# A change to a kernel

A Trainium2 kernel in Tile for eight cores. Each change is traced through the code before it is run; then its result is given, and at the end why.

## The inputs

From the reference program:

~~~python
kernel_name = 'mk_conv_seq_d1_conv_nhwc64_3f3014'
_drawn_inputs = setup_float32
def setup_float32(seed: int = 0):
    np.random.seed(seed)
    _w = jnp.asarray
    def _rec_inputs():
        import jax
        import jax.numpy as jnp
        _gk = jax.random.key(0)
        x = -8.161e-05 + 0.9999 * jax.random.normal(jax.random.fold_in(_gk, 1), (8, 512, 207, 64), jnp.float32)
        return x
    x = _rec_inputs()
    def _L0_conv_setup():
        import jax, jax.numpy as jnp
        import numpy as np
        from jax import lax
        _DEC_LO = np.array([-0.010597401784997278, 0.032883011666982945, 0.030841381835986965, -0.18703481171888114, -0.02798376941698385, 0.6308807679295904, 0.7148465705525415, 0.23037781330885523], dtype=np.float32)
        _DEC_HI = np.array([-0.23037781330885523, 0.7148465705525415, -0.6308807679295904, -0.02798376941698385, 0.18703481171888114, 0.030841381835986965, -0.032883011666982945, -0.010597401784997278], dtype=np.float32)
        _L = 8
        _LEVEL = 3
        _ANA_K = jnp.asarray(np.stack([_DEC_LO[::-1].copy(), _DEC_HI[::-1].copy()]))[:, None, :]
        _SYN_K = jnp.asarray(np.stack([_DEC_LO, _DEC_HI]))[None, :, :]
        def _dwt(sig):
            out = lax.conv_general_dilated(sig[:, None, :], _ANA_K, (2,), [(_L - 2, _L - 1)], dimension_numbers=('NCH', 'OIH', 'NCH'))
            return (out[:, 0], out[:, 1])
        def _idwt(ca, cd):
            lhs = jnp.stack([ca, cd], axis=1)
            out = lax.conv_general_dilated(lhs, _SYN_K, (1,), [(1, 1)], lhs_dilation=(2,), dimension_numbers=('NCH', 'OIH', 'NCH'))
            return out[:, 0]
        key = jax.random.key(0)
        ks = jax.random.split(key, 4)
        B, T, N, D = (8, 512, 207, 64)
        x = jax.random.normal(ks[0], (B, T, N, D), dtype=jnp.float32)
        component_weights = jax.random.normal(ks[1], (_LEVEL + 1, 1, 1, D, 1), dtype=jnp.float32) * 0.2
        proj_w = jax.random.normal(ks[2], (D, D), dtype=jnp.float32) * (1.0 / np.sqrt(D).astype(np.float32))
        proj_b = jax.random.normal(ks[3], (D,), dtype=jnp.float32) * 0.01
        return {'x': x, 'component_weights': component_weights, 'proj_w': proj_w, 'proj_b': proj_b}
    _L0_conv_all = _L0_conv_setup()
    _L0_conv_in = {k: v for k, v in _L0_conv_all.items() if k in ('component_weights', 'proj_w', 'proj_b', )}
    del _L0_conv_all
    return {
        "x": x,
        "L0_conv_component_weights": _L0_conv_in["component_weights"],
        "L0_conv_proj_w": _L0_conv_in["proj_w"],
        "L0_conv_proj_b": _L0_conv_in["proj_b"],
    }
def setup_float32(seed=0):
    import zlib
    import numpy as np
    out = dict(_drawn_inputs(seed))
    spreads = {}
    factors = {'L0_conv_proj_b': 4.73}
    for name, (base, spread) in spreads.items():
        noise = np.random.default_rng([zlib.crc32(name.encode()), seed]).standard_normal(out[name].shape)
        drawn = base * np.exp(spread * noise) if base else spread * noise
        out[name] = jnp.asarray(drawn.astype(out[name].dtype))
    for name, factor in factors.items():
        out[name] = (out[name] * factor).astype(out[name].dtype)
    return out
def setup_inputs():
    return {k: jnp.asarray(v).astype(jnp.bfloat16) for k, v in setup_float32(0).items()}
~~~

## The kernel

This version passes the check below.

~~~python
import numpy as np
import ml_dtypes
from concourse import mybir
import concourse.bass as bass
from concourse.libnrt import (
    PhysicalAddress,
    get_dma_mask_from_physical,
    logical_to_physical_core_id,
)
T, N, D, B = 512, 207, 64, 8
NC = 107
KT = 5
WIDTHS = (14, 14, 27, 52)
PAIRS = [(0, 0), (1, 0), (1, 1), (2, 1), (2, 2), (3, 2), (3, 3), (4, 3)]
BIAS_PAIRS = {(0, 0), (2, 1), (2, 2), (4, 3)}
G = 8
CW = G * D
N0 = 32
NB0 = 26
NS = 4
WORKERS = 7
ORDER = (1, 4, 5, 2, 3, 6, 7)
OPENING = [
    ("own", 0), (0, 1), (0, 4), (0, 2), (0, 5), (0, 3), (0, 6), (1, 1), (0, 7), (1, 4), (1, 5), (1, 2), ("own", 1),
    (1, 3), (1, 6), (1, 7), (2, 1), (2, 4), (2, 2), (2, 5), ("own", 2), (2, 3), (2, 6), (3, 1), (2, 7), (3, 4), (3, 5),
    ("own", 3), (3, 2), (3, 3), (3, 6), (3, 7),
]
def input_shard_spec():
    return {}
def _analysis(filt, n):
    m = (n + 13 - 8) // 2 + 1
    a = np.zeros((m, n))
    k = filt[::-1]
    for i in range(m):
        for j in range(8):
            t = 2 * i - 6 + j
            if 0 <= t < n:
                a[i, t] = k[j]
    return a
def _matrices():
    lo = np.array([-0.010597401784997278, 0.032883011666982945, 0.030841381835986965, -0.18703481171888114,
                   -0.02798376941698385, 0.6308807679295904, 0.7148465705525415, 0.23037781330885523], np.float32).astype(np.float64)
    hi = np.array([-0.23037781330885523, 0.7148465705525415, -0.6308807679295904, -0.02798376941698385,
                   0.18703481171888114, 0.030841381835986965, -0.032883011666982945, -0.010597401784997278], np.float32).astype(np.float64)
    l1, h1 = _analysis(lo, T), _analysis(hi, T)
    l2, h2 = _analysis(lo, l1.shape[0]), _analysis(hi, l1.shape[0])
    l3, h3 = _analysis(lo, l2.shape[0]), _analysis(hi, l2.shape[0])
    bands = [l3 @ l2 @ l1, h3 @ l2 @ l1, h2 @ l1, h1]
    a = np.zeros((KT, NC, T))
    off = 0
    for band, w in zip(bands, WIDTHS):
        for k, rows in enumerate(np.array_split(np.arange(band.shape[0]), KT)):
            a[k, off:off + len(rows)] = band[rows]
        off += w
    for k in range(KT):
        for j in range(4):
            assert (k, j) in PAIRS or not a[k, :, j * 128:(j + 1) * 128].any()
    ana = np.zeros((128, len(PAIRS), NC), np.float32)
    syn = np.zeros((NC + 1, len(PAIRS), 128), np.float32)
    for p, (k, j) in enumerate(PAIRS):
        blk = a[k, :, j * 128:(j + 1) * 128]
        ana[:, p, :] = blk.T
        syn[:NC, p, :] = blk
        if (k, j) in BIAS_PAIRS:
            syn[NC, p, :] = 1.0
    return ana.astype(ml_dtypes.bfloat16), syn.astype(ml_dtypes.bfloat16)
def _onehot():
    e = np.zeros((128, KT * NC), np.float32)
    for k in range(KT):
        off = k * NC
        for i, w in enumerate(WIDTHS):
            e[i, off:off + w] = 1.0
            off += w
    return e
def _spans(total, first):
    out, at = [], 0
    while at < total:
        g = first.pop(0) if first else G
        start = min(at, total - g)
        out.append((start, g, at - start))
        at = start + g
    return out
def _worker_chunks():
    return [(True, *c) for c in _spans(NB0, [4, 6])] + [(False, *c) for c in _spans(N, [])]
def _start(core):
    return core * 207 // 8
def _units(chunks):
    return [(0, (0, 1)), (0, (2, 3))] + [(c, (0, 1, 2, 3)) for c in range(1, len(chunks))]
def kernel(tc, ins, outs):
    nc = tc.nc
    bf, f32 = mybir.dt.bfloat16, mybir.dt.float32
    x, out = ins["x"], outs[0]
    cw, pw, pb = (ins["L0_conv_" + k][:] for k in ("component_weights", "proj_w", "proj_b"))
    ana_np, syn_np = _matrices()
    b16 = ml_dtypes.bfloat16
    ana_d = nc.inline_tensor(ana_np, name="ana_c")
    syn_d = nc.inline_tensor(syn_np, name="syn_c")
    misc_d = nc.inline_tensor(np.concatenate([np.eye(128), _onehot()], 1).astype(b16), name="misc_c")
    chunks = _worker_chunks()
    FIRST = sum(c[0] for c in chunks)
    units = _units(chunks)
    R = len(units)
    with (
        tc.sbuf_pool(name="const", bufs=1) as const,
        tc.sbuf_pool(name="slots", bufs=1) as slotp,
        tc.sbuf_pool(name="xin", bufs=6) as xp,
        tc.sbuf_pool(name="ct", bufs=2) as ctp,
        tc.sbuf_pool(name="yout", bufs=4) as yp,
        tc.psum_pool(name="ps1", bufs=2) as ps1p,
        tc.psum_pool(name="ps1b", bufs=1) as ps1bp,
        tc.psum_pool(name="ps2", bufs=2) as ps2p,
        tc.psum_pool(name="ps2b", bufs=1) as ps2bp,
        tc.psum_pool(name="ps3", bufs=2) as ps3p,
    ):
        ana = const.tile([128, len(PAIRS), NC], bf, name="ana")
        syn = const.tile([NC + 1, len(PAIRS), 128], bf, name="syn")
        misc = const.tile([128, 128 + KT * NC], bf, name="misc")
        eye, onehot = misc[:, :128], misc[0:4, 128:]
        pws = const.tile([64, 2, 64], bf, name="pws")
        cws = const.tile([4, 2, 64], bf, name="cws")
        zz = const.tile([128, CW], bf, name="zz")
        zz2 = const.tile([128, 8], bf, name="zz2")
        pblk = const.tile([128, 128], bf, name="pblk")
        scale = const.tile([128, KT, NC], f32, name="scale")
        cps = const.tile([NC + 1, 2, KT, CW], bf, name="cps")
        slots = [[slotp.tile([128, 4 * CW], bf, name=f"slot{w}_{s}") for s in range(NS)] for w in range(WORKERS)]
        with tc.manual_schedule():
            nc.vector.memset(zz[:], 0.0)
            warm = ps3p.tile([128, CW], f32, name="ps3")
            for i in range(8):
                nc.tensor.matmul(warm[:], lhsT=zz[:, :128], rhs=zz[:], start=True, stop=True)
            nc.scalar.dma_start(out=cws[:], in_=cw.rearrange("l a b d c -> (l a b) (d c)").unsqueeze(1).to_broadcast([4, 2, 64]))
            nc.scalar.dma_start(out=misc[:], in_=misc_d[:])
            nc.scalar.dma_start(out=ana[:], in_=ana_d[:])
            nc.scalar.dma_start(out=pws[:], in_=pw.unsqueeze(1).to_broadcast([64, 2, 64]))
            nc.scalar.dma_start(out=syn[:], in_=syn_d[:])
            pid = nc.partition_id()
            nc.gpsimd.dma_start(
                out=cps[NC:NC + 1, :, :, :].rearrange("p b k (g d) -> p (b k g) d", g=G),
                in_=pb.rearrange("(o d) -> o d", o=1).unsqueeze(1).to_broadcast([1, 2 * KT * G, D]),
            )
            nc.scalar.copy(zz2[:], zz[:, :8])
            nc.vector.memset(pblk[:], 0.0)
            sa = ps1p.tile([128, 4 * NC], f32, name="a1")
            sb = ps1bp.tile([128, NC], f32, name="b1")
            cw2 = cws[:].rearrange("p a d -> p (a d)")
            nc.tensor.matmul(sa[:], lhsT=cw2, rhs=onehot[:, :4 * NC], start=True, stop=True)
            nc.tensor.matmul(sb[:], lhsT=cw2, rhs=onehot[:, 4 * NC:], start=True, stop=True)
            nc.vector.tensor_copy(scale[:, 0:4, :], sa[:].rearrange("p (k c) -> p k c", k=4))
            nc.vector.tensor_copy(scale[:, 4, :], sb[:])
            pst = ps2p.tile([128, 64], f32, name="a2")
            nc.tensor.matmul(pst[:], lhsT=pws[:].rearrange("p a d -> p (a d)"), rhs=eye[0:64, 0:64], start=True, stop=True)
            nc.vector.tensor_copy(pblk[0:64, 0:64], pst[0:64, :])
            nc.vector.tensor_copy(pblk[64:128, 64:128], pst[64:128, :])
        count = [0]
        class Chunk:
            def __init__(self, xt, yflat, n):
                self.xt, self.cols, self.gs = xt, n * D, n // 2
                self.y = yflat.rearrange("p (j c) -> p j c", j=4)
                self.cp = cps[:, count[0] % 2]
                count[0] += 1
                self.ct = ctp.tile([128, 4, KT, NC], bf, name="ct")
                self.b1 = self.b2 = None
            def analyse(self, g):
                if self.b1 is None:
                    self.b1 = ps1bp.tile([128, 4, NC], f32, name="b1")
                a1 = ps1p.tile([128, 4, NC], f32, name="a1")
                for p, (k, j) in enumerate(PAIRS):
                    first = p == 0 or PAIRS[p - 1][0] != k
                    last = p == len(PAIRS) - 1 or PAIRS[p + 1][0] != k
                    dst = a1[:, k, :] if k < 4 else self.b1[:, g, :]
                    nc.tensor.matmul(dst, lhsT=self.xt[:, j, g * 128:(g + 1) * 128], rhs=ana[:, p, :], start=first, stop=last)
                nc.vector.tensor_tensor(out=self.ct[:, g, 0:4, :], in0=a1[:], in1=scale[:, 0:4, :], op=mybir.AluOpType.mult)
                nc.vector.tensor_tensor(out=self.ct[:, g, 4, :], in0=self.b1[:, g, :], in1=scale[:, 4, :], op=mybir.AluOpType.mult)
            def project(self, g):
                if self.b2 is None:
                    self.b2 = ps2bp.tile([NC, 4, 128], f32, name="b2")
                a2 = ps2p.tile([NC, 4, 128], f32, name="a2")
                for k in range(KT):
                    dst = a2[:, k, :] if k < 4 else self.b2[:, g, :]
                    nc.tensor.matmul(dst, lhsT=self.ct[:, g, k, :], rhs=pblk[:], start=True, stop=True)
                nc.scalar.copy(self.cp[0:NC, 0:4, g * 128:(g + 1) * 128], a2[:])
                if g == self.gs - 1:
                    nc.scalar.copy(self.cp[0:NC, 4, :self.cols].rearrange("p (g c) -> p g c", g=self.gs), self.b2[:, :self.gs, :])
            def synthesise(self):
                out = []
                for j in range(4):
                    a3 = ps3p.tile([128, CW], f32, name="ps3")
                    a3 = a3[:, :self.cols]
                    nc.tensor.matmul(a3, lhsT=eye, rhs=self.xt[:, j, :self.cols], start=True, stop=False)
                    mine = [p for p in range(len(PAIRS)) if PAIRS[p][1] == j]
                    for p in mine:
                        nc.tensor.matmul(a3, lhsT=syn[:, p, :], rhs=self.cp[:, PAIRS[p][0], :self.cols], start=False, stop=p == mine[-1])
                    out.append(nc.scalar.copy(self.y[:, j, :], a3) if j % 2 else nc.vector.tensor_copy(self.y[:, j, :], a3))
                return out
        def compute(xt, yflat, n):
            ch = Chunk(xt, yflat, n)
            for g in range(ch.gs):
                ch.analyse(g)
                ch.project(g)
            return ch.synthesise()
        def store(eng, b, n0, end, src, c0, js=(0, 1, 2, 3), n=None):
            n = n or end
            eng.dma_start(
                out=out[b, js[0] * 128:(js[-1] + 1) * 128, n0 + c0:n0 + end, :].rearrange("(j p) n d -> p j (n d)", p=128),
                in_=src.rearrange("p (j c) -> p j c", j=len(js))[:, :, c0 * D:end * D],
            )
        def load_chunk(c, after=None):
            b0, n0, n, _ = chunks[c]
            if b0:
                src = x[0, :, bass.ds(start + n0, n), :]
            else:
                src = x[bass.ds(pid, 1), :, n0:n0 + n, :].rearrange("o t n d -> (o t) n d")
            xt = xp.tile([128, 4, CW], bf, name="xt")
            load = nc.sync.dma_start(out=xt[:, :, :n * D], in_=src.rearrange("(j p) n d -> p j (n d)", p=128))
            if after is not None:
                for ins in after:
                    tc.add_manual_dep(load.ins, ins.ins.name, mybir.DependencyInfo(mybir.DependencyClass.Sync, mybir.DependencyReason.DATA),
                                      reason="keep the queue free for the sends")
            return xt
        start = (pid * 207) // 8
        xts = [load_chunk(c) for c in range(FIRST)]
        ys = [const.tile([128, 4 * chunks[c][2] * D], bf, name=f"y{c}") for c in range(FIRST)]
        done = []
        with tc.manual_schedule(engines={mybir.EngineType.PE, mybir.EngineType.Activation, mybir.EngineType.DVE}):
            chs = [Chunk(xts[0], ys[0][:], chunks[0][2])]
            chs[0].analyse(0)
            chs[0].analyse(1)
            for c in range(FIRST):
                ch = chs[c]
                for g in range(ch.gs):
                    if g >= 2:
                        ch.analyse(g)
                    ch.project(g)
                if c + 1 < FIRST:
                    chs.append(Chunk(xts[c + 1], ys[c + 1][:], chunks[c + 1][2]))
                    chs[-1].analyse(0)
                    chs[-1].analyse(1)
                done.append(ch.synthesise())
        nsem = WORKERS * NS + NS + 1
        with tc.collective(
            replica_groups=[list(range(8))],
            shared_outs=[s[:] for ws in slots for s in ws],
            sems=nsem,
        ) as cc:
            recv = [[cc.sems[w * NS + s] for s in range(NS)] for w in range(WORKERS)]
            credit = cc.sems[WORKERS * NS:WORKERS * NS + NS]
            hello = cc.sems[WORKERS * NS + NS]
            def rank_of(arm):
                return arm.logical % 8
            def phys_of(arm, rank):
                return logical_to_physical_core_id(arm.logical - arm.logical % 8 + rank, arm.node_id_4)
            engines_of = {w: (16 if w < 4 else 8) for w in range(1, 8)}
            with tc.If(pid == 0, preferred_fallthrough_block=False) as cmp, tc.manual_schedule(engines={mybir.EngineType.SP, mybir.EngineType.Pool}):
                def own(c):
                    _, n0, n, c0 = chunks[c]
                    last = c == FIRST - 1
                    store(nc.sync, 0, n0, n - (NB0 - _start(1) if last else 0), ys[c][:, :4 * n * D], c0, n=n)
                def take(i, w):
                    c, js = units[i]
                    b0, n0, n, c0 = chunks[c]
                    slot = slots[w - 1][i % NS]
                    cc.wait_inc(recv[w - 1][i % NS], engines_of[w], acquire=[slot[:]])
                    store(nc.sync, 0 if b0 else w, (_start(w) if b0 else 0) + n0, n, slot[:, :len(js) * n * D], c0, js)
                def credits(i):
                    if i + NS < R:
                        for arm in tc.SwitchCoreId([mybir.EngineType.Pool]):
                            if rank_of(arm) == 0:
                                for w in ORDER:
                                    pa = PhysicalAddress.from_phys(phys_of(arm, w), node_id=arm.node_id_4)
                                    mask = get_dma_mask_from_physical(arm.pa.phys, phys_of(arm, w))
                                    cc.remote_sem_update(credit[i % NS], pid=pa.pnc, routing_id=pa.rid,
                                                         dma_engine_mask=1 << (mask.bit_length() - 1),
                                                         release=[slots[w - 1][i % NS][:]])
                for step in OPENING:
                    own(step[1]) if step[0] == "own" else take(*step)
                for i in range(R):
                    if i >= NS:
                        for w in ORDER:
                            take(i, w)
                    credits(i)
                cc.wait_inc(hello, WORKERS, block_collective=True)
            with cmp.Else():
                for arm in tc.SwitchCoreId([mybir.EngineType.Pool]):
                    if rank_of(arm):
                        dst = phys_of(arm, 0)
                        pa = PhysicalAddress.from_phys(dst, node_id=arm.node_id_4)
                        mask = get_dma_mask_from_physical(arm.pa.phys, dst)
                        cc.remote_sem_update(hello, pid=pa.pnc, routing_id=pa.rid, dma_engine_mask=1 << (mask.bit_length() - 1))
                ahead = 3
                i = 0
                for c, (b0, n0, n, c0) in enumerate(chunks):
                    if c < FIRST:
                        y = ys[c]
                    else:
                        y = yp.tile([128, 4 * CW], bf, name="y")
                        done.append(compute(xts[c], y[:, :4 * n * D], n))
                    if FIRST <= c + ahead < len(chunks):
                        xts.append(load_chunk(c + ahead, done[c]))
                    while i < R and units[i][0] == c:
                        js = units[i][1]
                        s = i % NS
                        if i >= NS:
                            cc.wait_inc(credit[s], 1, block_collective=True)
                        for arm in tc.SwitchCoreId([mybir.EngineType.Pool]):
                            r = rank_of(arm)
                            if r:
                                dst = phys_of(arm, 0)
                                pa = PhysicalAddress.from_phys(dst, node_id=arm.node_id_4)
                                cc.remote_dma(slots[r - 1][s][:, :len(js) * n * D], y[:, js[0] * n * D:(js[-1] + 1) * n * D],
                                              remote_sem=recv[r - 1][s], pid=pa.pnc, routing_id=pa.rid,
                                              dma_engine_mask=get_dma_mask_from_physical(arm.pa.phys, dst))
                        i += 1
~~~

## The check

Each version is built for the chip and then run in the instruction-level simulator with its race detector on. The run must end, and the outputs must be finite and agree with the reference within bounds. A version can fail by a data race, a semaphore race, a deadlock, NaN or inf, wrong values, a read of memory that it has not written, or a refusal by the build. The simulator fills memory that was never written with NaN and refuses most reads of bytes that still belong to an earlier tile. Tile gives a tile its slot at its first write; tiles of one tag take their slots in the order in which the code first writes them, while other ready work may be reordered; a deadlock over slots is found when the kernel is built.

## Change 1, to the kernel above

~~~diff
--- before.py
+++ after.py
@@ -21,7 +21,8 @@
 WORKERS = 7
 ORDER = (1, 4, 5, 2, 3, 6, 7)
 OPENING = [
-    ("own", 0), (0, 1), (0, 4), (0, 2), (0, 5), (0, 3), (0, 6), (1, 1), (0, 7), (1, 4), (1, 5), (1, 2), ("own", 1),
+    ("own", 0, (0, 1)), (0, 1), ("own", 0, (2, 3)), (0, 4), (0, 2), (0, 5), (0, 3), (0, 6), (1, 1), (0, 7), (1, 4), (1, 5),
+    (1, 2), ("own", 1),
     (1, 3), (1, 6), (1, 7), (2, 1), (2, 4), (2, 2), (2, 5), ("own", 2), (2, 3), (2, 6), (3, 1), (2, 7), (3, 4), (3, 5),
     ("own", 3), (3, 2), (3, 3), (3, 6), (3, 7),
 ]
@@ -107,7 +108,7 @@
         tc.sbuf_pool(name="ct", bufs=2) as ctp,
         tc.sbuf_pool(name="yout", bufs=4) as yp,
         tc.psum_pool(name="ps1", bufs=2) as ps1p,
-        tc.psum_pool(name="ps1b", bufs=1) as ps1bp,
+        tc.psum_pool(name="ps1b", bufs=2) as ps1bp,
         tc.psum_pool(name="ps2", bufs=2) as ps2p,
         tc.psum_pool(name="ps2b", bufs=1) as ps2bp,
         tc.psum_pool(name="ps3", bufs=2) as ps3p,
@@ -127,7 +128,7 @@
         with tc.manual_schedule():
             nc.vector.memset(zz[:], 0.0)
             warm = ps3p.tile([128, CW], f32, name="ps3")
-            for i in range(8):
+            for _ in range(6):
                 nc.tensor.matmul(warm[:], lhsT=zz[:, :128], rhs=zz[:], start=True, stop=True)
             nc.scalar.dma_start(out=cws[:], in_=cw.rearrange("l a b d c -> (l a b) (d c)").unsqueeze(1).to_broadcast([4, 2, 64]))
             nc.scalar.dma_start(out=misc[:], in_=misc_d[:])
@@ -146,6 +147,8 @@
             cw2 = cws[:].rearrange("p a d -> p (a d)")
             nc.tensor.matmul(sa[:], lhsT=cw2, rhs=onehot[:, :4 * NC], start=True, stop=True)
             nc.tensor.matmul(sb[:], lhsT=cw2, rhs=onehot[:, 4 * NC:], start=True, stop=True)
+            for _ in range(2):
+                nc.tensor.matmul(warm[:], lhsT=zz[:, :128], rhs=zz[:], start=True, stop=True)
             nc.vector.tensor_copy(scale[:, 0:4, :], sa[:].rearrange("p (k c) -> p k c", k=4))
             nc.vector.tensor_copy(scale[:, 4, :], sb[:])
             pst = ps2p.tile([128, 64], f32, name="a2")
@@ -159,19 +162,20 @@
                 self.y = yflat.rearrange("p (j c) -> p j c", j=4)
                 self.cp = cps[:, count[0] % 2]
                 count[0] += 1
-                self.ct = ctp.tile([128, 4, KT, NC], bf, name="ct")
-                self.b1 = self.b2 = None
+                self.ct = None
+                self.b2 = None
             def analyse(self, g):
-                if self.b1 is None:
-                    self.b1 = ps1bp.tile([128, 4, NC], f32, name="b1")
+                b1 = ps1bp.tile([128, NC], f32, name="b1")
                 a1 = ps1p.tile([128, 4, NC], f32, name="a1")
                 for p, (k, j) in enumerate(PAIRS):
                     first = p == 0 or PAIRS[p - 1][0] != k
                     last = p == len(PAIRS) - 1 or PAIRS[p + 1][0] != k
-                    dst = a1[:, k, :] if k < 4 else self.b1[:, g, :]
+                    dst = a1[:, k, :] if k < 4 else b1[:]
                     nc.tensor.matmul(dst, lhsT=self.xt[:, j, g * 128:(g + 1) * 128], rhs=ana[:, p, :], start=first, stop=last)
+                if self.ct is None:
+                    self.ct = ctp.tile([128, 4, KT, NC], bf, name="ct")
                 nc.vector.tensor_tensor(out=self.ct[:, g, 0:4, :], in0=a1[:], in1=scale[:, 0:4, :], op=mybir.AluOpType.mult)
-                nc.vector.tensor_tensor(out=self.ct[:, g, 4, :], in0=self.b1[:, g, :], in1=scale[:, 4, :], op=mybir.AluOpType.mult)
+                nc.vector.tensor_tensor(out=self.ct[:, g, 4, :], in0=b1[:], in1=scale[:, 4, :], op=mybir.AluOpType.mult)
             def project(self, g):
                 if self.b2 is None:
                     self.b2 = ps2bp.tile([NC, 4, 128], f32, name="b2")
@@ -223,19 +227,22 @@
         ys = [const.tile([128, 4 * chunks[c][2] * D], bf, name=f"y{c}") for c in range(FIRST)]
         done = []
         with tc.manual_schedule(engines={mybir.EngineType.PE, mybir.EngineType.Activation, mybir.EngineType.DVE}):
-            chs = [Chunk(xts[0], ys[0][:], chunks[0][2])]
-            chs[0].analyse(0)
-            chs[0].analyse(1)
-            for c in range(FIRST):
-                ch = chs[c]
+            chs = [Chunk(xts[c], ys[c][:], chunks[c][2]) for c in range(FIRST)]
+            ahead = [(ch, g) for ch in chs for g in range(ch.gs)]
+            def analyse_next():
+                if ahead:
+                    ch, g = ahead.pop(0)
+                    ch.analyse(g)
+            analyse_next()
+            for ch in chs:
                 for g in range(ch.gs):
-                    if g >= 2:
-                        ch.analyse(g)
+                    if g:
+                        analyse_next()
+                    elif ch is chs[0]:
+                        analyse_next()
+                        analyse_next()
                     ch.project(g)
-                if c + 1 < FIRST:
-                    chs.append(Chunk(xts[c + 1], ys[c + 1][:], chunks[c + 1][2]))
-                    chs[-1].analyse(0)
-                    chs[-1].analyse(1)
+                analyse_next()
                 done.append(ch.synthesise())
         nsem = WORKERS * NS + NS + 1
         with tc.collective(
@@ -252,10 +259,11 @@
                 return logical_to_physical_core_id(arm.logical - arm.logical % 8 + rank, arm.node_id_4)
             engines_of = {w: (16 if w < 4 else 8) for w in range(1, 8)}
             with tc.If(pid == 0, preferred_fallthrough_block=False) as cmp, tc.manual_schedule(engines={mybir.EngineType.SP, mybir.EngineType.Pool}):
-                def own(c):
+                def own(c, js=(0, 1, 2, 3)):
                     _, n0, n, c0 = chunks[c]
                     last = c == FIRST - 1
-                    store(nc.sync, 0, n0, n - (NB0 - _start(1) if last else 0), ys[c][:, :4 * n * D], c0, n=n)
+                    src = ys[c][:, js[0] * n * D:(js[-1] + 1) * n * D]
+                    store(nc.sync, 0, n0, n - (NB0 - _start(1) if last else 0), src, c0, js, n=n)
                 def take(i, w):
                     c, js = units[i]
                     b0, n0, n, c0 = chunks[c]
@@ -273,7 +281,7 @@
                                                          dma_engine_mask=1 << (mask.bit_length() - 1),
                                                          release=[slots[w - 1][i % NS][:]])
                 for step in OPENING:
-                    own(step[1]) if step[0] == "own" else take(*step)
+                    own(*step[1:]) if step[0] == "own" else take(*step)
                 for i in range(R):
                     if i >= NS:
                         for w in ORDER:
~~~

### Trace

1. Hunks in order.
   - `OPENING`: `("own", 0)` becomes `("own", 0, (0, 1))` and `("own", 0, (2, 3))`, with `(0, 1)` taken between them.
   - `ps1b` goes from `bufs=1` to `bufs=2` (PSUM, tag `b1`).
   - Warm-up: 6 matmuls before the constant loads, 2 more after the `sb` matmul, all into `warm` (tag `ps3`).
   - `Chunk`: `ct` is created lazily; `b1` becomes a `[128, NC]` tile per `analyse` call.
   - First phase: all four chunks are built up front, and a list `ahead` feeds `analyse_next`.
   - `own` gains `js` and slices `ys[c]`; the caller becomes `own(*step[1:])`.

2. `OPENING` and `own`. `_spans(26, [4, 6])` gives (0,4,0), (4,6,0), (10,8,0), (18,8,0), so `FIRST` is 4. For c=0, n=4, js=(0, 1) the source is `ys[0][:, 0:512]`, and `store` splits it as j=2, c=256 against `out[0, 0:256, 0:4, :]`. js=(2, 3) gives columns 512:1024 against rows 256:512. Together they cover all 1024 columns and 512 rows once. For c=3, `_start(1)` is 25, so end = 8 − 1 = 7 and `n=n` stays 8: the rearrange sees 4·8·64 columns, as before. `own(*step[1:])` passes either (1,) or (0, (0, 1)). The receives keep their order, so the `take` waits are unaltered. Does the early half read bytes of `ys[0]` still being written? Tile tracks the writes by `self.y[:, j, :]` in `synthesise`, and the store depends on them. Correct.

3. Warm-up. `zz` is memset before the first matmul. `warm` is `[128, 512]` f32, 2048 bytes, one bank of tag `ps3`. Could a later `ps3` tile take that slot before the last two matmuls? They are written before any `synthesise` call, tag `ps3` has two slots, and the release depends on all accessors. TensorE completes matmuls in program order. `sa` and `sb` are in other pools, so the added matmuls disturb neither their data nor their bits.

4. First-phase order, run by hand. The chunk widths 4, 6, 8, 8 give gs = 2, 3, 4, 4, so `ahead` holds 13 entries.
   - Before the loop: (0,0).
   - Chunk 0: at g=0 (0,1), (1,0); project 0; at g=1 (1,1); project 1; then (1,2); synthesise.
   - Chunk 1: project 0; (2,0); project 1; (2,1); project 2; then (2,2); synthesise.
   - Chunk 2: project 0; (2,3); project 1; (3,0); project 2; (3,1); project 3; then (3,2); synthesise.
   - Chunk 3: project 0; (3,3); then the list is empty.

   That is 5 + 3 + 4 + 1 = 13, and every `project(g)` follows its `analyse(g)`. No `ct` part is read unwritten.

5. `ct` slots, two of them. `ct` of chunk 2 is first written at (2,0), after `project` (0,1), the last reader of chunk 0's `ct`. `ct` of chunk 3 is first written at (3,0), after `project` (1,2). Would creating the tiles up front have mattered? No: a slot is taken at the first write, and the first writes come in the order 0, 1, 2, 3, those of chunks 2 and 3 after the last readers just named, so there is no cycle on the engines held in order.

6. `cps` halves. `count[0]` gives 0, 1, 2, 3 for the four chunks, hence halves 0, 1, 0, 1. Project (2,0) writes half 0 after `synthesise` of chunk 0 read it, and Tile tracks that WAR. The bias row `NC` is written once by the gpsimd DMA, which `project` does not overwrite. `b2` has one slot: its copy at `g == self.gs - 1` precedes the next chunk's first write to it.

7. The name `ahead`. It is a list here and is rebound by `ahead = 3` in the `Else` branch. `analyse_next` only reads it and is never called after the first phase; `compute` uses `ch.analyse` directly. Nothing breaks.

8. `b1` operands. `dst = b1[:]` is `[128, 107]` f32, 428 bytes, inside one bank. Only k=4 uses it: PAIRS entry (4,3), with start and stop both true, so there is a single matmul per tile. The DVE multiply reads `b1[:]` as its only PSUM input, `scale` being in SBUF. Legal. `sb` shares tag `b1` at the same size, and its reader `tensor_copy(scale[:, 4, :], sb[:])` comes before the slot is reused.

9. PSUM space, since a slot was added. Per partition PSUM has 8 banks of 2 KiB. Slots as declared:
   - `ps1`, tag `a1`: 4·107·4 = 1712 bytes, 2 slots.
   - `ps1b`, tag `b1`: 107·4 = 428 bytes, 2 slots.
   - `ps2`, tag `a2`: 4·128·4 = 2048 bytes, 2 slots.
   - `ps2b`, tag `b2`: 2048 bytes, 1 slot.
   - `ps3`, tag `ps3`: 2048 bytes, 2 slots.

   In raw bytes this is 3424 + 856 + 4096 + 2048 + 4096 = 14520, below 16384. Does the raw sum decide? Tile pads a PSUM tile to one bank, and two live tiles never share a bank. Each slot therefore costs 2048 bytes: 2 + 2 + 2 + 1 + 2 = 9 banks, 18432 bytes. The old text had 2 + 1 + 2 + 1 + 2 = 8, exactly full.

10. Can anything relieve the ninth bank? All five PSUM pools open in the same `with` and stay open to the end of the kernel, so none lends its space to another. The shrink of `b1` from 1712 to 428 bytes saves nothing once each slot is rounded up. The Trainium skill's PSUM page gives 16 KiB per partition in eight banks of 2 KiB and requires one matmul output to stay in one bank, so unpadded packing of the 1712-byte `a1` slots would straddle a boundary: the rounding is needed there as well. The one way out would be rounding the two 428-byte slots of `ps1b` together as a pool; the statement that two live tiles never share a bank speaks against it.

11. Remaining places. The SBUF tiles are unchanged in size. The semaphores, credits and `remote_dma` calls are untouched.

12. Weighing. The ordering changes, the split store and the lazy `ct` all hold. The one fault is the PSUM total: `ps1b` with `bufs=2` asks for a ninth bank where eight exist. It is met when pools are given addresses, before any instruction runs, and on every schedule. The forecast is a refusal by the build for lack of PSUM space.

Verdict before the run: the build refuses it (chance of passing: 10 in 100).

### Result

The version was refused by the build.

~~~text
ValueError: Not enough space for pool "ps3" with 4 kb per partition, max_allocated=0 in MemoryType.PSUM. There was 1 banks left
Pool allocated at kernel.py:139
~~~

## Trying a fix

Steps 9 and 10 found this: tiles round up to banks, so the 4 kb of "ps3" are its two slots, and the pools before it hold 2 + 2 + 2 + 1 = 7 of eight, hence "1 banks left". The second `ps1b` slot is the excess; one slot restores eight banks.

~~~diff
--- before.py
+++ after.py
@@ -109,5 +109,5 @@
         tc.sbuf_pool(name="yout", bufs=4) as yp,
         tc.psum_pool(name="ps1", bufs=2) as ps1p,
-        tc.psum_pool(name="ps1b", bufs=2) as ps1bp,
+        tc.psum_pool(name="ps1b", bufs=1) as ps1bp,
         tc.psum_pool(name="ps2", bufs=2) as ps2p,
         tc.psum_pool(name="ps2b", bufs=1) as ps2bp,
~~~

The pools now ask for 2 + 1 + 2 + 1 + 2 = 8 banks. The risk is that every `analyse` reuses the single `b1` slot: its matmul waits for the preceding `analyse` multiply, which stands earlier in the order of DVE and needs only earlier work, a `ct` slot included. No cycle follows. The new first-phase order was never run, so a hidden fault there is possible but unlikely. Chance of passing: 90 in 100.

The patched version passed the check.

The run confirms that one `ps1b` slot cures the refusal and that the rest of the change passes with it; each hunk was not tested alone, and the patched version was not run on a chip. The patch gives up the second `b1` slot, so the k = 4 matmul of one `analyse` can no longer overlap the multiply that reads the previous `b1`. The split store, the lazy `ct` and the new first-phase order remain.

## Why change 1 failed

The rule is that PSUM slots are counted in whole banks over all pools open together, and the total may not pass eight. The eight banks of 2 KiB per partition come from the Trainium skill's PSUM page; the padding of each tile to a bank is Tile's. Before the change `bufs=1` on `ps1b` protected these lines: the pools filled PSUM exactly, with nothing to spare.

On a chip. The build refuses this version, so no program exists and nothing reaches a chip.

The trace in hindsight. The forecast was right, and step 9 decided it by counting banks instead of the raw 14520 bytes; step 10 closed the packing doubt. Step 4's count of 13 holds: its 5 is the call before the loop together with chunk 0's four, (0,1), (1,0), (1,1) and (1,2), and the other chunks make 3, 4 and 1. The refused build ran no instruction, so it could not test the waits and values that steps 2 to 7 rest on. The patched version keeps the lines they trace and passed, which agrees with them without proving each alone.

To carry over. When a change raises `bufs` on a PSUM pool, or adds a pool or a tag there, count slots in whole 2 KiB banks over all pools open together, against eight; shrinking a tile that already fits in one bank saves nothing.
